# A change to a kernel

A Trainium2 kernel in Tile for eight cores. Each change is traced through the code before it is run; then its result is given, and at the end why.

## The inputs

From the reference program:

~~~python
kernel_name = 'mk_xattn_ffn_d1_seqx_r4_12f050'
~~~

The reference program's inputs, by name, type and shape, before any split over the cores:

~~~text
x: bfloat16 [8, 256, 512]
ctx_2048: bfloat16 [8, 256, 512]
L0_xattn_time_decay: bfloat16 [512]
L0_xattn_time_first: bfloat16 [512]
L0_ffn_gate_kernel: bfloat16 [512, 8]
L0_ffn_wi_0: bfloat16 [8, 512, 512]
L0_ffn_wi_1: bfloat16 [8, 512, 512]
L0_ffn_wo: bfloat16 [8, 512, 512]
~~~

## The kernel

This version passes the check below.

~~~python
import concourse.bass as bass
from concourse import mybir
from concourse.libnrt import PhysicalAddress, get_dma_mask_from_physical, logical_to_physical_core_id
from concourse.masks import make_identity
F32 = mybir.dt.float32
F16 = mybir.dt.float16
BF = mybir.dt.bfloat16
I32 = mybir.dt.int32
ALU = mybir.AluOpType
ACT = mybir.ActivationFunctionType
AX = mybir.AxisListType
ET = mybir.EngineType
EPS = 1e-5
T, C, E = 256, 512, 8
CH = 64
NOV = 7
NCH = E + NOV
def input_shard_spec():
    b = ("core_a", "core_b", "hbm")
    return {"x": (b, None, None), "ctx_2048": (b, None, None)}
def kernel(tc, ins, outs):
    nc = tc.nc
    x, ctx = ins["x"], ins["ctx_2048"]
    td, tf = ins["L0_xattn_time_decay"], ins["L0_xattn_time_first"]
    gate = ins["L0_ffn_gate_kernel"]
    wi0, wi1, wo = ins["L0_ffn_wi_0"], ins["L0_ffn_wi_1"], ins["L0_ffn_wo"]
    out = outs[0]
    V, S, G, PE = nc.vector, nc.scalar, nc.gpsimd, nc.tensor
    with (
        tc.sbuf_pool(name="c", bufs=1) as cp,
        tc.sbuf_pool(name="w", bufs=1) as wp,
        tc.psum_pool(name="acc", bufs=1) as acc,
        tc.psum_pool(name="ps", bufs=2) as ps,
    ):
        mine = [cp.tile([128, 256], BF, name=f"mine{q}") for q in range(4)]
        every = [cp.tile([128, 8, 256], BF, name=f"every{q}") for q in range(4)]
        xs = cp.tile([128, 2, C], BF, name="xs")
        xn = cp.tile([128, 2, C], BF, name="xn")
        x1s = cp.tile([128, 2, C], F32, name="x1s")
        wi = wp.tile([128, E, 2, 4, 512], BF, name="wi")
        wos = wp.tile([128, E, 4, 512], BF, name="wos")
        idf = cp.tile([128, 128], F32, name="idf")
        idb = cp.tile([128, 128], BF, name="idb")
        one = cp.tile([128, 128], BF, name="one")
        tri = cp.tile([128, 128], BF, name="tri")
        io64 = cp.tile([128, 1, CH], BF, name="io64")
        iov = cp.tile([128, NOV * CH], F16, name="iov")
        io7 = cp.tile([1, NOV, 1], F32, name="io7")
        one9 = cp.tile([128, E + 1], F32, name="one9")
        thr = cp.tile([128, 1, 3], F32, name="thr")
        nch = cp.tile([128, E + 1], F32, name="nch")
        mk = cp.tile([128, 2, E], BF, name="mk")
        cw = cp.tile([128, 2, E], BF, name="cw")
        def small(shape, name, dt=F32):
            return cp.tile(shape, dt, name=name)
        with tc.manual_schedule():
            with tc.sbuf_pool(name="k", bufs=1) as kp:
                S.preload_act_table_set("natural_log_exp_and_others")
                cs = kp.tile([128, 2, C], BF, name="cs")
                tds, tfs = kp.tile([128, 4], BF, name="tds"), kp.tile([128, 4], BF, name="tfs")
                gs = kp.tile([128, 4, E], BF, name="gs")
                nc.sync.dma_start(out=xs[:, 0, :], in_=x[0, 0:128, :])
                S.dma_start(out=xs[:, 1, :], in_=x[0, 128:256, :])
                nc.sync.dma_start(out=cs[:], in_=ctx[0].rearrange("(i p) c -> p i c", p=128))
                S.dma_start(out=tds[:], in_=td.rearrange("(p j) -> p j", j=4))
                S.dma_start(out=tfs[:], in_=tf.rearrange("(p j) -> p j", j=4))
                nc.sync.dma_start(out=gs[:], in_=gate.rearrange("(p j) e -> p j e", j=4))
                for e in range(E):
                    nc.sync.dma_start(out=wi[:, e, 0], in_=wi0[e].rearrange("(p k) m -> p k m", k=4))
                    nc.sync.dma_start(out=wi[:, e, 1], in_=wi1[e].rearrange("(p k) m -> p k m", k=4))
                for h in range(2):
                    for e in range(E):
                        nc.sync.dma_start(out=wos[:, e, :, 256 * h:256 * h + 256],
                                          in_=wo[e, :, 256 * h:256 * h + 256].rearrange("(p k) m -> p k m", k=4))
                epsc = cp.tile([128, 1], F32, name="epsc")
                V.memset(one[:], 1.0)
                V.memset(epsc[:], EPS)
                V.memset(one9[:], 1.0)
                V.memset(nch[:, 0:1], 0.0)
                for k in range(3):
                    V.memset(thr[:, :, k], CH * (k + 1) + 0.5)
                make_identity(nc, idf[:])
                G.memset(tri[:], 1.0)
                G.affine_select(out=tri[:], in_=tri[:], pattern=[[1, 128]], compare_op=ALU.is_ge, fill=0.0, base=0, channel_multiplier=-1)
                V.tensor_copy(idb[:], idf[:])
                aa = kp.tile([128, 4, T + 1], F32, name="aa")
                bb = kp.tile([128, 4, T + 1], F32, name="bb")
                G.memset(bb[:, :, 0], 1e-35)
                def warm(n):
                    wu = ps.tile([128, 4, 128], F32, name="h")
                    for _ in range(n):
                        PE.matmul(wu[:], one[:], one[:].unsqueeze(1).to_broadcast([128, 4, 128]), start=True, stop=True)
                warm(10)
                kn = kp.tile([128, 2, C], F32, name="kn")
                mv = kp.tile([128, 2, 2], F32, name="mv")
                lv = kp.tile([128, 2], F32, name="lv")
                rs = kp.tile([128, 2], F32, name="rs")
                st = kp.tile([128, 2, 6], F32, name="st")
                for i in range(2):
                    V.bn_stats(st[:, i, :], xs[:, i, :])
                    V.bn_aggr(mv[:, i, :], st[:, i, :])
                    S.activation(lv[:, i:i + 1], mv[:, i, 1:2], ACT.Ln, bias=epsc[:])
                    S.activation(rs[:, i:i + 1], lv[:, i:i + 1], ACT.Exp, scale=-0.5)
                for i in range(2):
                    V.tensor_scalar(kn[:, i, :], xs[:, i, :], mv[:, i, 0:1], rs[:, i:i + 1], ALU.subtract, ALU.mult)
                etd, ew = kp.tile([128, 4], F32, name="etd"), kp.tile([128, 4], F32, name="ew")
                tfc, eu = kp.tile([128, 4], F32, name="tfc"), kp.tile([128, 4], F32, name="eu")
                G.tensor_scalar(tfc[:], tfs[:], 64.0, None, ALU.min)
                S.activation(etd[:], tds[:], ACT.Exp)
                S.activation(eu[:], tfc[:], ACT.Exp)
                S.activation(ew[:], etd[:], ACT.Exp, scale=-1.0)
                deu = kp.tile([128, 4, 128], F32, name="deu")
                for j in range(4):
                    (V if j < 2 else G).tensor_scalar(deu[:, j, :], idf[:], eu[:, j:j + 1], None, ALU.mult)
                vT = kp.tile([128, 4, T], BF, name="vT")
                xT = kp.tile([128, 4, T], BF, name="xT")
                vps = ps.tile([128, 4, T], BF, name="y")
                for j in range(4):
                    for i in range(2):
                        PE.transpose(vps[:, j, 128 * i:128 * i + 128], cs[:, i, j::4], idb[:])
                S.copy(vT[:], vps[:])
                kT = [ps.tile([128, 2, T], F32, name="g") for _ in range(2)]
                for i in range(2):
                    for j in range(4):
                        PE.transpose(kT[j // 2][:, j % 2, 128 * i:128 * i + 128], kn[:, i, j::4], idf[:])
                gm = ps.tile([128, 1, E], F32, name="y")
                for j in range(4):
                    PE.matmul(gm[:, 0, :], one[:], gs[:, j, :], start=(j == 0), stop=(j == 3))
                gc = kp.tile([128, 4, E], F32, name="gc")
                gch = kp.tile([128, 2, 4, E], BF, name="gch")
                V.scalar_tensor_tensor(gc[:], gm[:].to_broadcast([128, 4, E]), -1.0 / C, gs[:], ALU.mult, ALU.add)
                V.tensor_copy(gch[:, 0], gc[:])
                V.tensor_tensor(gch[:, 1], gc[:], gch[:, 0], ALU.subtract)
                G.tensor_scalar(aa[:, :, 0], vT[:, :, 0], 1e-35, None, ALU.mult)
                nm = kp.tile([128, 4], F32, name="nm")
                ek = kp.tile([128, 4, T], F32, name="ek")
                ev = kp.tile([128, 4, T], F32, name="ev")
                yT = kp.tile([128, 4, T], F32, name="yT")
                yh = kp.tile([128, 4, T], BF, name="yh")
                yl = kp.tile([128, 4, T], BF, name="yl")
                ld = kp.tile([128, 4, T], F32, name="ld")
                num = kp.tile([128, 4, T], F32, name="num")
                for h in range(2):
                    V.tensor_reduce(nm[:, 2 * h:2 * h + 2], kT[h][:], AX.X, ALU.max, negate=True)
                    for j in (2 * h, 2 * h + 1):
                        S.activation(ek[:, j, :], kT[h][:, j % 2, :], ACT.Exp, bias=nm[:, j:j + 1])
                        G.tensor_tensor(ev[:, j, :], ek[:, j, :], vT[:, j, :], ALU.mult)
                xps = ps.tile([128, 4, T], BF, name="y")
                x1 = [acc.tile([128, C], F32, name=f"x1_{i}") for i in range(2)]
                def scan(dst, src, j):
                    V.tensor_tensor_scan(dst[:, j, 1:], ew[:, j:j + 1].to_broadcast([128, T]), src[:, j, :], 0.0, ALU.mult, ALU.add)
                def den(j):
                    d = ps.tile([128, T], F32, name="h")
                    PE.matmul(d[:], deu[:, j, :], ek[:, j, :], start=True, stop=False)
                    PE.matmul(d[:], idf[:], bb[:, j, :T], start=False, stop=True)
                    S.activation(ld[:, j, :], d[:], ACT.Ln)
                    S.activation(ld[:, j, :], ld[:, j, :], ACT.Exp, scale=-1.0)
                def fin(j):
                    V.scalar_tensor_tensor(num[:, j, :], ev[:, j, :], eu[:, j:j + 1], aa[:, j, :T], ALU.mult, ALU.add)
                    (V if j == 3 else G).tensor_tensor(yT[:, j, :], num[:, j, :], ld[:, j, :], ALU.mult)
                def split(j):
                    S.copy(yh[:, j, :], yT[:, j, :])
                    (V if j == 3 else G).tensor_tensor(yl[:, j, :], yT[:, j, :], yh[:, j, :], ALU.subtract)
                warm(6)
                scan(bb, ek, 0)
                scan(bb, ek, 1)
                den(0)
                scan(aa, ev, 0)
                fin(0)
                for j in range(4):
                    for i in range(2):
                        PE.transpose(xps[:, j, 128 * i:128 * i + 128], xs[:, i, j::4], idb[:])
                den(1)
                S.copy(xT[:], xps[:])
                scan(aa, ev, 1)
                scan(bb, ek, 2)
                fin(1)
                scan(bb, ek, 3)
                split(0)
                for i in range(2):
                    PE.matmul(x1[i][:], idb[:], xs[:, i, :], start=True, stop=False)
                den(2)
                scan(aa, ev, 2)
                den(3)
                fin(2)
                split(1)
                scan(aa, ev, 3)
                split(2)
                fin(3)
                split(3)
                lg = [ps.tile([128, E], F32, name="y") for _ in range(2)]
                def addy(j):
                    for i in range(2):
                        for k, yy in enumerate((yh, yl)):
                            PE.matmul(x1[i][:, j::4], yy[:, j, 128 * i:128 * i + 128], idb[:], start=False, stop=(j == 3 and k == 1))
                def lgy(j):
                    for i in range(2):
                        for k, (yy, h) in enumerate(((yh, 0), (yh, 1), (yl, 0))):
                            PE.matmul(lg[i][:], yy[:, j, 128 * i:128 * i + 128], gch[:, h, j, :], start=False, stop=(j == 3 and k == 2))
                for i in range(2):
                    for j in range(4):
                        for h in range(2):
                            PE.matmul(lg[i][:], xT[:, j, 128 * i:128 * i + 128], gch[:, h, j, :], start=(j == 0 and h == 0), stop=False)
                for j in range(3):
                    warm(2)
                    addy(j)
                    lgy(j)
                warm(3)
                lgy(3)
                addy(3)
                top = small([128, 2, 8], "top")
                for i in range(2):
                    V.max(top[:, i, :], lg[i][:])
                for i in range(2):
                    V.tensor_scalar(mk[:, i, :], lg[i][:], top[:, i, 1:2], None, ALU.is_ge)
                rt = ps.tile([128, 3, E], F32, name="g")
                PE.matmul(rt[:, 0, :], tri[:], mk[:, 0, :], start=True, stop=True)
                PE.matmul(rt[:, 1, :], one[:], mk[:, 0, :], start=True, stop=False)
                PE.matmul(rt[:, 1, :], tri[:], mk[:, 1, :], start=False, stop=True)
                PE.matmul(rt[:, 2, :], one[:], mk[:, 0, :], start=True, stop=False)
                PE.matmul(rt[:, 2, :], one[:], mk[:, 1, :], start=False, stop=True)
                mv2, lv2, rs2, nb2 = small([128, 2, 2], "mv2"), small([128, 2], "lv2"), small([128, 2], "rs2"), small([128, 2], "nb2")
                st2 = small([128, 2, 6], "st2")
                warm(11)
                for i in range(2):
                    V.bn_stats(st2[:, i, :], x1[i][:])
                    V.bn_aggr(mv2[:, i, :], st2[:, i, :])
                    S.activation(lv2[:, i:i + 1], mv2[:, i, 1:2], ACT.Ln, bias=epsc[:])
                    S.activation(rs2[:, i:i + 1], lv2[:, i:i + 1], ACT.Exp, scale=-0.5)
                G.iota(io64[:, 0, :], pattern=[[1, CH]], base=1, channel_multiplier=0, allow_small_or_imprecise_dtypes=True)
                G.iota(iov[:], pattern=[[1, NOV * CH]], base=1 + CH, channel_multiplier=0, allow_small_or_imprecise_dtypes=True)
                G.iota(io7[:, :, 0], pattern=[[1, NOV]], base=0, channel_multiplier=0, allow_small_or_imprecise_dtypes=True)
            with tc.sbuf_pool(name="m", bufs=1) as mp, tc.sbuf_pool(name="r", bufs=2) as rp:
                P = mp.tile([128, 2, NCH * CH], BF, name="P")
                CT = mp.tile([128, 8, T], BF, name="CT")
                gT = mp.tile([128, NCH, 4, CH], BF, name="gT")
                pm = small([128, 2, E], "pm", BF)
                V.tensor_tensor(pm[:], rt[:, 0:2, :], mk[:], ALU.mult)
                for i in range(2):
                    V.scalar_tensor_tensor(nb2[:, i:i + 1], mv2[:, i, 0:1], -1.0, rs2[:, i:i + 1], ALU.mult, ALU.mult)
                    S.activation(xn[:, i, :], x1[i][:], ACT.Identity, bias=nb2[:, i:i + 1], scale=rs2[:, i:i + 1])
                    V.tensor_tensor(P[:, i, :E * CH].rearrange("p (e s) -> p e s", e=E), io64[:].to_broadcast([128, E, CH]),
                                    pm[:, i, :].unsqueeze(2).to_broadcast([128, E, CH]), ALU.is_equal)
                nv = small([128, 2], "nv")
                ee = small([128, 2, E], "ee")
                em = small([128, 2, E], "em")
                z, rz = small([128, 2], "z"), small([128, 2], "rz")
                V.scalar_tensor_tensor(nv[:], top[:, :, 0], -1.0, rs2[:], ALU.mult, ALU.mult)
                for i in range(2):
                    S.activation(ee[:, i, :], lg[i][:], ACT.Exp, bias=nv[:, i:i + 1], scale=rs2[:, i:i + 1])
                xg = {}
                def gather(b):
                    n = min(256, NCH * CH - 256 * b)
                    t = mp.tile([128, 4, 256], BF, name="xg", bufs=3)
                    xg[b] = t
                    for kp_ in range(2):
                        g = ps.tile([128, 2, 256], F32, name="g")
                        for kk in range(2):
                            for i in range(2):
                                PE.matmul(g[:, kk, :n], xn[:, i, 2 * kp_ + kk::4], P[:, i, 256 * b:256 * b + n], start=(i == 0), stop=(i == 1))
                        if kp_ == 1 or b > 1:
                            S.copy(t[:, 2 * kp_:2 * kp_ + 2, :n], g[:, :, :n])
                        else:
                            V.tensor_copy(t[:, 2 * kp_:2 * kp_ + 2, :n], g[:, :, :n])
                gather(0)
                dum = small([128, 2], "dum")
                S.activation(dum[:], ee[:, :, 0], ACT.Silu)
                gather(1)
                wic = {}
                def s1(c):
                    h = ps.tile([128, 2, 4, CH], F32, name="h")
                    xc = xg[c // 4][:, :, CH * (c % 4):CH * (c % 4) + CH]
                    for u in range(2):
                        w = wi[:, c, u] if c < E else wic[c, u][:]
                        for m in range(4):
                            for k in range(4):
                                PE.matmul(h[:, u, m, :], w[:, k, m::4], xc[:, k, :], start=(k == 0), stop=(k == 3))
                    s = rp.tile([128, 4, CH], BF, name="s")
                    S.activation(s[:], h[:, 0], ACT.Silu)
                    V.tensor_tensor(gT[:, c], h[:, 1], s[:], ALU.mult)
                def ovw(c):
                    for u in range(2):
                        late = c >= NCH - 2
                        t = mp.tile([128, 4, 512], BF, name=f"wic{c}{u}" if late else "wic", bufs=1 if late else 4)
                        wic[c, u] = t
                        (G if late else V).tensor_copy(t[:], wi[:, bass.ds(regs[c - E], 1), u].rearrange("p o k m -> p (o k) m"))
                s1(0)
                cmp3, inc = small([128, E, 3], "cmp3"), small([128, E + 1], "inc")
                t1, sv, tv = small([128, 2, E], "t1"), small([128, 2, E], "sv"), small([128, 2, 8], "tv")
                V.tensor_tensor(cmp3[:], rt[:, 2, :].unsqueeze(2).to_broadcast([128, E, 3]), thr[:].to_broadcast([128, E, 3]), ALU.is_gt)
                V.tensor_tensor(em[:], ee[:], mk[:], ALU.mult)
                V.tensor_reduce(nch[:, 1:], cmp3[:], AX.X, ALU.add)
                V.tensor_reduce(z[:], em[:], AX.X, ALU.add)
                V.tensor_tensor_scan(inc[:], one9[:], nch[:], 0.0, ALU.mult, ALU.add)
                V.reciprocal(rz[:], z[:])
                V.scalar_tensor_tensor(t1[:], inc[:, :E].unsqueeze(1).to_broadcast([128, 2, E]), float(CH), pm[:], ALU.mult, ALU.add)
                V.tensor_tensor(cw[:], em[:], rz[:].unsqueeze(2).to_broadcast([128, 2, E]), ALU.mult)
                V.scalar_tensor_tensor(sv[:], pm[:], CH + 0.5, t1[:], ALU.is_gt, ALU.mult)
                cmp_ = small([1, NOV, E], "cmp")
                eid, eidi = small([1, NOV], "eid"), small([1, NOV], "eidi", I32)
                V.tensor_tensor(cmp_[:], inc[0:1, 1:].unsqueeze(1).to_broadcast([1, NOV, E]), io7[:].to_broadcast([1, NOV, E]), ALU.is_le)
                for i in range(2):
                    V.max(tv[:, i, :], sv[:, i, :])
                V.tensor_reduce(eid[:], cmp_[:], AX.X, ALU.add)
                s1(1)
                V.tensor_scalar(eidi[:], eid[:], float(E - 1), None, ALU.min)
                pt = mp.tile([128, 2, 2, NOV * CH], BF, name="pt")
                ws = small([128, 2, 2], "ws", BF)
                wj = small([128, 2, 2, E], "wj")
                def pov(i):
                    for r in range(2):
                        V.tensor_scalar(pt[:, i, r, :], iov[:], tv[:, i, r:r + 1], None, ALU.is_equal)
                    V.tensor_tensor(P[:, i, E * CH:], pt[:, i, 0, :], pt[:, i, 1, :], ALU.add)
                pov(0)
                s1(2)
                pov(1)
                regs = nc.values_load_multi_w_load_instructions(
                    eidi[0:1, :], engines=[ET.DVE, ET.Pool, ET.Activation], min_val=0, max_val=E - 1,
                    skip_runtime_bounds_check_because="a count of at most 8, cut to 7")[1]
                s1(3)
                for i in range(2):
                    V.tensor_tensor(wj[:, i], sv[:, i, :].unsqueeze(1).to_broadcast([128, 2, E]), tv[:, i, 0:2].unsqueeze(2).to_broadcast([128, 2, E]), ALU.is_equal)
                for i in range(2):
                    V.tensor_tensor(wj[:, i], wj[:, i], cw[:, i, :].unsqueeze(1).to_broadcast([128, 2, E]), ALU.mult)
                with nc.allow_low_precision("one of the terms is not zero"):
                    V.tensor_reduce(ws[:], wj[:], AX.X, ALU.add)
                gather(2)
                s1(4)
                gather(3)
                wsl = ps.tile([128, 8], F32, name="y")
                for e in range(E):
                    a = 64 * (e % 2)
                    for i in range(2):
                        PE.matmul(wsl[a:a + 64, e // 2:e // 2 + 1], P[:, i, CH * e:CH * e + CH], cw[:, i, e:e + 1], start=(i == 0), stop=(i == 1), tile_position=(0, a))
                for q in range(4, 8):
                    n = 128 if q < 7 else 64
                    for i in range(2):
                        for r in range(2):
                            PE.matmul(wsl[:n, q:q + 1], pt[:, i, r, 128 * (q - 4):128 * (q - 4) + n], ws[:, i, r:r + 1], start=(i + r == 0), stop=(i + r == 2))
                wss = small([128, 8], "wss")
                S.copy(wss[:, :7], wsl[:, :7])
                S.copy(wss[:64, 7:], wsl[:64, 7:])
                s1(5)
                pps = []
                for b2 in range(2):
                    pp = ps.tile([128, 4, T], BF, name="y")
                    for b in range(4):
                        blk = 4 * b2 + b
                        n = min(128, NCH * CH - 128 * blk)
                        for i in range(2):
                            PE.transpose(pp[:n, b, 128 * i:128 * i + 128], P[:, i, 128 * blk:128 * blk + n], idb[:])
                    pps.append(pp)
                s1(6)
                ovw(E)
                ovw(NCH - 2)
                ovw(NCH - 1)
                s1(7)
                for c in range(E, NCH):
                    if c + 1 < NCH - 2:
                        ovw(c + 1)
                    s1(c)
                    for blk in ((0, 1) if c == E else (c - E + 1,)):
                        n = min(128, NCH * CH - 128 * blk)
                        S.activation(CT[:n, blk], pps[blk // 4][:n, blk % 4], ACT.Copy, scale=wss[:n, blk:blk + 1])
                    if c in (E + 2, E + 3):
                        S.copy(x1s[:, c - E - 2, :], x1[c - E - 2][:])
                fo, ysb, woc = [None] * 2, [None] * 2, {}
                def owo(h, q):
                    t = mp.tile([128, 2, 4, 256], BF, name="wic" if h else f"woc{q}", bufs=4 if h else 1)
                    for a in range(2):
                        c = 2 * q + a
                        if c < NCH:
                            woc[h, c] = t[:, a]
                            src = wos[:, bass.ds(regs[c - E], 1), :, 256 * h:256 * h + 256].rearrange("p o k m -> p (o k) m")
                            if a:
                                S.copy(t[:, a], src)
                            else:
                                G.tensor_copy(t[:, a], src)
                def s2(h, q2):
                    y = ps.tile([128, 2, 256], F32, name="y")
                    for q in (2 * q2, 2 * q2 + 1):
                        for k in range(4):
                            for a in range(2):
                                c = 2 * q + a
                                if c < NCH:
                                    w = wos[:, c, k, 256 * h:256 * h + 256] if c < E else woc[h, c][:, k, :]
                                    PE.matmul(y[64 * a:64 * a + 64, q % 2, :], gT[:, c, k, :], w, start=(k == 0), stop=(k == 3), tile_position=(0, 64 * a))
                    d = ysb[h][:, 2 * q2:2 * q2 + 2, :]
                    if q2 < 3:
                        (S.copy if q2 % 2 else V.tensor_copy)(d, y[:])
                    else:
                        S.copy(d[:, 0, :], y[:, 0, :])
                        V.tensor_copy(d[:64, 1, :], y[:64, 1, :])
                def comb(h):
                    for i in range(2):
                        for q in range(8):
                            n = 128 if q < 7 else 64
                            PE.matmul(fo[h][:, i, :], CT[:n, q, 128 * i:128 * i + 128], ysb[h][:n, q, :], start=(q == 0), stop=(q == 7))
                        V.tensor_tensor(mine[2 * h + i][:], fo[h][:, i, :], x1s[:, i, 256 * h:256 * h + 256], ALU.add)
                for h in range(2):
                    fo[h] = acc.tile([128, 2, 256], F32, name=f"x1_{h}")
                    ysb[h] = mp.tile([128, 8, 256], BF, name="ysb", bufs=2)
                for q in range(4, 8):
                    owo(0, q)
                for q2 in range(4):
                    s2(0, q2)
                for q in range(4, 8):
                    owo(1, q)
                s2(1, 0)
                comb(0)
                for q2 in range(1, 4):
                    s2(1, q2)
                comb(1)
        with tc.collective(replica_groups=[list(range(8))], shared_outs=[e[:] for e in every], sems=4) as cc:
            for arm in tc.SwitchCoreId([ET.Pool], n=128):
                base = arm.logical - arm.logical % 8
                rank = arm.logical % 8
                dst = logical_to_physical_core_id(base, arm.node_id_4, trn_type="TRN2")
                pa = PhysicalAddress.from_phys(dst)
                mask = get_dma_mask_from_physical(arm.pa.phys, dst)
                if rank:
                    for q in range(4):
                        cc.remote_dma(every[q][:, rank], mine[q][:], remote_sem=cc.sems[q], pid=pa.pnc, routing_id=pa.rid, dma_engine_mask=mask)
                else:
                    cc.wait_entry_barrier(synchronizes=[every[0][:]])
                    for q in range(4):
                        total = sum(
                            get_dma_mask_from_physical(logical_to_physical_core_id(base + r, arm.node_id_4, trn_type="TRN2"), dst).bit_count()
                            for r in range(1, 8)
                        )
                        cc.wait_inc(cc.sems[q], total, acquire=[every[q][:]])
        pid = nc.sync.partition_id()
        with tc.If(pid == 0):
            for q in range(4):
                h, i = q // 2, q % 2
                o = out[:, 128 * i:128 * i + 128, 256 * h:256 * h + 256]
                nc.sync.dma_start(out=o[0], in_=mine[q][:])
                nc.sync.dma_start(out=o[1:].rearrange("b p f -> p b f"), in_=every[q][:, 1:, :])
~~~

## The check

Each version is built for the chip and then run in the instruction-level simulator with its race detector on. The run must end, and the outputs must be finite and agree with the reference within bounds. A version can fail by a data race, a semaphore race, a deadlock, NaN or inf, wrong values, a read of memory that it has not written, or a refusal by the build. The simulator fills memory that was never written with NaN and refuses most reads of bytes that still belong to an earlier tile. Tile gives a tile its slot at its first write; tiles of one tag take their slots in the order in which the code first writes them, while other ready work may be reordered; a deadlock over slots is found when the kernel is built.

## Change 1, to the kernel above

~~~diff
--- before.py
+++ after.py
@@ -160,18 +160,18 @@
                     (V if j == 3 else G).tensor_tensor(yT[:, j, :], num[:, j, :], ld[:, j, :], ALU.mult)
                 def split(j):
                     S.copy(yh[:, j, :], yT[:, j, :])
-                    (V if j == 3 else G).tensor_tensor(yl[:, j, :], yT[:, j, :], yh[:, j, :], ALU.subtract)
+                    (V if j >= 2 else G).tensor_tensor(yl[:, j, :], yT[:, j, :], yh[:, j, :], ALU.subtract)
+                for j in range(4):
+                    for i in range(2):
+                        PE.transpose(xps[:, j, 128 * i:128 * i + 128], xs[:, i, j::4], idb[:])
+                S.copy(xT[:], xps[:])
                 warm(6)
                 scan(bb, ek, 0)
                 scan(bb, ek, 1)
                 den(0)
                 scan(aa, ev, 0)
                 fin(0)
-                for j in range(4):
-                    for i in range(2):
-                        PE.transpose(xps[:, j, 128 * i:128 * i + 128], xs[:, i, j::4], idb[:])
                 den(1)
-                S.copy(xT[:], xps[:])
                 scan(aa, ev, 1)
                 scan(bb, ek, 2)
                 fin(1)
@@ -185,8 +185,8 @@
                 fin(2)
                 split(1)
                 scan(aa, ev, 3)
+                fin(3)
                 split(2)
-                fin(3)
                 split(3)
                 lg = [ps.tile([128, E], F32, name="y") for _ in range(2)]
                 def addy(j):
@@ -202,10 +202,9 @@
                         for h in range(2):
                             PE.matmul(lg[i][:], xT[:, j, 128 * i:128 * i + 128], gch[:, h, j, :], start=(j == 0 and h == 0), stop=False)
                 for j in range(3):
-                    warm(2)
+                    warm(2 - j)
                     addy(j)
                     lgy(j)
-                warm(3)
                 lgy(3)
                 addy(3)
                 top = small([128, 2, 8], "top")
@@ -236,10 +235,12 @@
                 gT = mp.tile([128, NCH, 4, CH], BF, name="gT")
                 pm = small([128, 2, E], "pm", BF)
                 V.tensor_tensor(pm[:], rt[:, 0:2, :], mk[:], ALU.mult)
+                cmp3 = small([128, E, 3], "cmp3")
+                V.tensor_tensor(cmp3[:], rt[:, 2, :].unsqueeze(2).to_broadcast([128, E, 3]), thr[:].to_broadcast([128, E, 3]), ALU.is_gt)
                 for i in range(2):
                     V.scalar_tensor_tensor(nb2[:, i:i + 1], mv2[:, i, 0:1], -1.0, rs2[:, i:i + 1], ALU.mult, ALU.mult)
                     S.activation(xn[:, i, :], x1[i][:], ACT.Identity, bias=nb2[:, i:i + 1], scale=rs2[:, i:i + 1])
-                    V.tensor_tensor(P[:, i, :E * CH].rearrange("p (e s) -> p e s", e=E), io64[:].to_broadcast([128, E, CH]),
+                    (G if i else V).tensor_tensor(P[:, i, :E * CH].rearrange("p (e s) -> p e s", e=E), io64[:].to_broadcast([128, E, CH]),
                                     pm[:, i, :].unsqueeze(2).to_broadcast([128, E, CH]), ALU.is_equal)
                 nv = small([128, 2], "nv")
                 ee = small([128, 2, E], "ee")
@@ -285,9 +286,8 @@
                         wic[c, u] = t
                         (G if late else V).tensor_copy(t[:], wi[:, bass.ds(regs[c - E], 1), u].rearrange("p o k m -> p (o k) m"))
                 s1(0)
-                cmp3, inc = small([128, E, 3], "cmp3"), small([128, E + 1], "inc")
+                inc = small([128, E + 1], "inc")
                 t1, sv, tv = small([128, 2, E], "t1"), small([128, 2, E], "sv"), small([128, 2, 8], "tv")
-                V.tensor_tensor(cmp3[:], rt[:, 2, :].unsqueeze(2).to_broadcast([128, E, 3]), thr[:].to_broadcast([128, E, 3]), ALU.is_gt)
                 V.tensor_tensor(em[:], ee[:], mk[:], ALU.mult)
                 V.tensor_reduce(nch[:, 1:], cmp3[:], AX.X, ALU.add)
                 V.tensor_reduce(z[:], em[:], AX.X, ALU.add)
~~~

### Trace

1. Hunks, in order.
   - `split`: `yl` for j=2 moves from G to V.
   - The `xps` transposes (tag "y") and `S.copy(xT[:], xps[:])` move ahead of `warm(6)`.
   - `fin(3)` now precedes `split(2)`.
   - `warm(2)` becomes `warm(2 - j)`, and `warm(3)` goes (tag "h").
   - `cmp3` is computed earlier, reading `rt[:, 2, :]` (tag "g"). Its old creation and computation after `s1(0)` go.
   - The i=1 write of `P[:, i, :E * CH]` moves from V to G.

2. Does the earlier `xps` upset tag "y"? First writes run `vps`, `gm`, `xps`, `lg[0]`, `lg[1]`, as before. `vps` frees at `S.copy(vT[:], vps[:])`, and `gm` frees at the `gc` computation on V. Both readers stand earlier than the transposes and depend on nothing later. `lg[0]` and `lg[1]` then take the slots left by `gm` and `xps`. The `xps` reader, `S.copy(xT...)`, stands before any `lg` matmul. Each "y" tile is at most 2 KiB, one bank. The transposes read `xs` and `idb`, which are long written. Closed.

3. Does the moved copy block S? S runs the four `ek` exponentials, then `xT`, then the `ld` work of `den(0)`. The copy waits for PE transposes, and these precede `den(0)` on PE and need only step 2's releases. No cycle.

4. j=2 split: V runs `scan(aa, ev, 3)`, the `num[3]` and `yT[3]` of `fin(3)`, then `yl[2]`. `fin(3)` needs `ld[3]` from S, whose instructions in `den(3)` come before the split copies of j=1 and 2. `yl[2]` needs `S.copy(yh[2])`, which needs G's `yT[2]`, which needs `num[2]`, issued on V earlier, in `fin(2)`. G's queue is `yT[2]`, then `yl[1]`, whose `yh[1]` rests on `yT[1]`. No arrow returns to V's later work. The operands are the same SBUF tiles, legal on V.

5. `split(3)`: S copies `yh[3]` from V's `yT[3]`, then V writes `yl[3]`. `fin(3)` is still before it, so the read has a writer. `addy(2)` and `lgy(2)` read `yh[2]` and `yl[2]`, both written above them.

6. Warm loop: j=0 gives 2 matmuls, j=1 gives 1, j=2 gives 0. With n=0, `wu = ps.tile(...)` is created and never written. Does it hold an "h" slot? A slot is given at first write, and there is none, so no slot is taken and nothing reads it. The later "h" tiles, `warm(11)` and `s1`, keep their order. Filler matmuls feed no output, so the removed `warm(3)` drops no data. The accumulation groups are untouched: `lg` stops at j=3,k=2 and `x1` stops at j=3,k=1, each in its own bank.

7. `cmp3`: it is written after `pm` by V from `rt[:, 2, :]` and `thr`. `rt` is complete after five PE matmuls, and `thr` was set at the start. One PSUM input, one SBUF input; the Trainium skill's PSUM page permits at most one PSUM tensor input on this engine. The bytes are in `cp`, under the same name, and the reader `V.tensor_reduce(nch[:, 1:], cmp3[:]...)` comes later. The last read of `rt` is now before `gather(0)`, so the "g" bank frees sooner; `gather` can only gain a slot.

8. P on G: inputs `io64` and `pm` and output `P` are all SBUF, so GpSimd's PSUM ban does not bite. `is_equal` on G: the Trainium skill does not say it is refused, and its GPSIMD page discusses compare-producing bodies. 0/1 and ranks up to 64 are exact in BF16. The `io64` write by G's iota covers the same partitions, so each core reads its own.

9. Does G write `P` before the old `kp` bytes are free? G needs `pm`, which needs `rt`. The `rt` matmuls follow `addy(3)` on PE, the last reader of `yh` and `yl`, and matmuls complete in program order. The other `kp` readers fed those results. So even the G half, disjoint from V's `P[:, 0]`, comes after every `kp` use.

10. Readers of `P`: `gather` on PE, like the later `wsl` matmuls and `pps` transposes, reads both i, and Tile adds the wait on G. `pov(1)` writes columns 512 onward, disjoint from G's 0..511. G's later work, the late `ovw` included, comes after. Nothing G waits for here (`pm`) depends on G's own later work.

11. Numerics: each value is computed by the same formula, and `yl` is an fp32 subtraction on either engine. No shape changes.

12. Weighing: no fault followed. The riskiest new access is G's write of `P[:, 1, :512]`; it is closed by `pm` coming from `rt`, behind `addy(3)`. Residual doubt lies in `is_equal` on that engine and the unwritten `wu`. The forecast is a pass.

Verdict before the run: it passes the check (chance of passing: 86 in 100).

### Result

The version was refused by the build.

~~~text
AssertionError: tensor_tensor on nc.gpsimd: is_equal with in0 dt.bfloat16, in1 dt.bfloat16 and out dt.bfloat16 has no Pool-engine datapath: with a floating-point out the Pool engine runs only pow, or add, subtract and mult on floating-point inputs (neuron-cc: NCC_IBIR766 "the Pool engine only supports pow/add/subtract/mult for float TensorTensor", or NCC_IXCG966 / NCC_IXCG083 when in0 is a 32- or 64-bit integer); use nc.vector.tensor_tensor
~~~

## Trying a fix

The build refuses a `tensor_tensor` on `nc.gpsimd` with `is_equal`, in0, in1 and out all bfloat16. The message says that with a floating-point out the Pool engine runs only pow, or add, subtract and mult on floating-point inputs. The one line that matches is the write of `P[:, i, :E * CH]`: `io64`, `pm` and `P` are all `BF`, and the change turned `V.tensor_tensor` into `(G if i else V).tensor_tensor`, so i=1 goes to G. Step 8 left this legality open and supplied no ground for it. The repair tried here puts the comparison on an engine that has it as a `tensor_tensor`, which is V, as the message advises. The other `tensor_tensor` calls on G use mult or subtract on floating-point tiles. The moved `cmp3` uses `is_gt`, but on V. So only this engine choice is undone and the rest of the change stays.

~~~diff
--- before.py
+++ after.py
@@ -241,5 +241,5 @@
                     V.scalar_tensor_tensor(nb2[:, i:i + 1], mv2[:, i, 0:1], -1.0, rs2[:, i:i + 1], ALU.mult, ALU.mult)
                     S.activation(xn[:, i, :], x1[i][:], ACT.Identity, bias=nb2[:, i:i + 1], scale=rs2[:, i:i + 1])
-                    (G if i else V).tensor_tensor(P[:, i, :E * CH].rearrange("p (e s) -> p e s", e=E), io64[:].to_broadcast([128, E, CH]),
+                    V.tensor_tensor(P[:, i, :E * CH].rearrange("p (e s) -> p e s", e=E), io64[:].to_broadcast([128, E, CH]),
                                     pm[:, i, :].unsqueeze(2).to_broadcast([128, E, CH]), ALU.is_equal)
                 nv = small([128, 2], "nv")
~~~

With both comparisons on V, as in the passing kernel, no G `tensor_tensor` carries a comparison. No tile or byte is added. What the refusal may have hidden is the rest of the change, including the unwritten `wu` at `warm(0)`, the earlier `xps` and the earlier `cmp3`. The "y" order is unchanged and the moved readers wait on nothing later, so these look sound. The unwritten tile is the chief doubt that remains. Chance of passing: 86 in 100.

The patched version passed the check.

The run confirms that with the comparison back on V the build accepts the kernel and the check passes, though the patched version was not run on a chip. The patch cures the fault for the check and gives up only the move of the i=1 half of `P` to G. No other printed line needs mending. "Supplied no ground for it" is false: step 8 offered "its GPSIMD page discusses compare-producing bodies", a weak ground. The unwritten `wu` passed with the rest, and no run tested it alone.

## Why change 1 failed

The deciding rule is the builder's own, known here from its message: an operation that V accepts may have no Pool datapath for the same operand types. In the passing kernel the statement named V for both values of i, and that engine choice is what protected it.

On a chip. The build refuses this version, so no program exists and nothing reaches a chip.

The trace in hindsight. Step 8 went wrong. It took `is_equal` on G as legal because it knew of no refusal, and leaned on the GPSIMD page's compare-producing bodies. Those are notes on the speed of Q7 code, not a list of operations that `tensor_tensor` accepts.

The printed code gave a hint rather than proof: in the passing kernel every `G.tensor_tensor` uses mult or subtract, and every tensor-with-tensor comparison is on V. The new line was the only one to break that split. The builder's rule, which the trace did not have, is what decides the case.

Step 12 listed `is_equal` among the residual doubts but ranked the order of G's write of `P` as the riskiest access. The patched version keeps the edits on slots, order and `cmp3`, and it passed.

To carry over. When a change moves a `tensor_tensor` to the Pool engine, check the ALU operation together with the dtypes: with floating-point inputs and a floating-point output the builder accepts only pow, add, subtract and mult, so a bfloat16 `tensor_tensor` with `is_equal` must stay on the Vector engine.
